# A change to a kernel

A Trainium2 kernel in raw Bass. Each change is traced through the code before it is run; then its result is given, and at the end why.

## The inputs

The reference program's inputs, by name, type and shape:

~~~text
L0_attn_hidden_states: float32 [1, 2048, 512]
L0_attn_w_in: float32 [1284, 512]
L0_attn_conv_w: float32 [768, 4]
L0_attn_conv_b: float32 [768]
L0_attn_A_log: float32 [4]
L0_attn_D: float32 [4]
L0_attn_dt_bias: float32 [4]
L0_attn_w_out: float32 [512, 512]
L0_attn_ln1_w: float32 [512]
L0_attn_ln2_w: float32 [512]
L0_attn_gate_w: float32 [1792, 512]
L0_attn_up_w: float32 [1792, 512]
L0_attn_down_w: float32 [512, 1792]
L0_ffn_qweight: int32 [512, 512]
L0_ffn_scales: float32 [512, 8]
L0_ffn_zeros: float32 [512, 8]
L0_ffn_lora_A: float32 [16, 512]
L0_ffn_lora_B: float32 [512, 16]
L0_ffn_bias: float32 [512]
~~~

## The kernel

This version passes the check below. Parts that the changes do not touch are left out, as marked.

~~~python
import itertools
from contextlib import ExitStack
import concourse.bass as bass
from concourse import mybir
ALU = mybir.AluOpType
ACT = mybir.ActivationFunctionType
F32 = mybir.dt.float32
F16 = mybir.dt.float16
BF16 = mybir.dt.bfloat16
I32 = mybir.dt.int32
AX_X = mybir.AxisListType.X
P = 128
EPS = 1e-5
ACT_SCALE = 2.0 ** 9
# ... lines 15 to 19 left out
N_WARM = 9
K_CS = 80
N_SP = 16
PARTS = ((0, 0), (0, 1), (1, 0))
def build(nc, x_in, w_in_t, conv_w, conv_b, a_log, d_skip, dt_bias, w_out_t, ln1_w, ln2_w,
          gate_t, up_t, down_t, q_t, scales_t, zeros_t, lora_a, lora_b_t, bias, out):
    T, DM = x_in.shape
    KB = DM // P
# ... lines 28 to 36 stand in the diff
    ST = 512
    NS = T // ST
    CH = ST // P
    NCH = T // P
    PAIR = 2 * P
# ... lines 42 to 46 left out
    with ctx:
        def sb(name, shape, dt=F32):
            return ctx.enter_context(nc.sbuf_tensor(name, shape, dt))
        def sem(name):
            return ctx.enter_context(nc.semaphore(name))
# ... lines 52 to 54 left out
        raw_gu = sb("raw_gu", [P, 2, KB, PAIR])
        raw_d = sb("raw_d", [P, 2, DM])
        xs = sb("xs", [P, NCH, DM])
# ... lines 58 to 63 left out
        xbc, szs = ([t[:, b * ST:(b + n) * ST].rearrange("p (b t) -> p b t", b=n) for t in (stage, raw)]
# ... lines 65 to 72 left out
        x_t = sb("x_t", [P, CH, DM])
        x_half = x_t[:, :, :].rearrange("p j n -> p (j n)").bitcast(F16)
        w_gu = [x_half[:, 2048 * p:2048 * (p + 1)].rearrange("p (g k n) -> p g k n", g=2, k=KB) for p in range(2)]
        n0 = sb("n0", [P, DM])
# ... lines 77 to 79 left out
        n0_p, hn_p, h2n_p = (sb(name, [P, 2, DM], F16) for name in ("n0_p", "hn_p", "h2n_p"))
        x2 = sb("x2", [P, 2, DM])
        junk = sb("junk", [P, DM], BF16)
        pre = sb("pre", [P, 2, ST + NTAP - 1])
        hist = sb("hist", [P, CB, NTAP - 1])
        th = sb("th", [P, 2, ST])
        tm = sb("tm", [P, 2, 2, P])
        Ld = sb("Ld", [P, H, P])
        S = sb("S", [P, 2, H, P])
# ... lines 89 to 116 left out
        d_tmps = [x2[:, 0, :], x2[:, 1, :], n0[:, :]]
        early = h2[:, :, :, :].rearrange("p a k t -> p (a k) t").bitcast(F32)
# ... lines 119 to 124 stand in the diff
        cT_all = raw_gu[:, :, :, :].rearrange("p g k n -> p (g k n)").bitcast(F16)
        cT = [cT_all[:, 1024 * s:1024 * (s + 1)].rearrange("p (a k t) -> p a k t", a=2, k=KB) for s in range(NC)]
        o_t = [x_t[:, s, :] for s in range(NC)]
# ... lines 128 to 130 left out
        ident = sb("ident", [P, P])
# ... lines 132 to 137 left out
        cw = sb("cw", [P, CB, NTAP])
        cb = sb("cb", [P, CB])
        al = sb("al", [P, H])
        dsk = sb("dsk", [P, H])
        dtb = sb("dtb", [P, H])
        ln1 = sb("ln1", [P, KB])
# ... lines 144 to 153 left out
        d_f = sb("d_f", [P, 1])
        d_i = sb("d_i", [P, 1])
        d_ih = sb("d_ih", [P, 1])
# ... lines 157 to 168 left out
        st6 = sb("st6", [P, 2, 6])
# ... lines 170 to 181 left out
        a_neg = sb("a_neg", [P, H])
# ... lines 183 to 187 left out
        B_P = (0, 1, 2)
# ... lines 189 to 204 left out
        def bank(b):
            return PS[:, b, :]
        def heads(b):
            return PS[:, b, :].rearrange("p (h q) -> p h q", h=H)
        def chunk_of(t, c):
            return t[:, bass.ds(c, 1), :].rearrange("p o n -> p (o n)")
# ... lines 211 to 217 stand in the diff
        s_acc = [sem(f"s_acc{k}") for k in range(3)]
        s_xb = [sem(f"s_xb{k}") for k in range(2)]
# ... lines 220 to 235 stand in the diff
            sem(n) for n in "e_Ld e_wv e_ecs e_G e_S e_SD e_cs_cut e_cs_b".split())
        e_Cdec, e_xds, e_Y, e_y, e_dstate, e_state, e_n1, e_wo = (
            sem(n) for n in "e_Cdec e_xds e_Y e_y e_dstate e_state e_n1 e_wo".split())
        e_x2, e_ssq, e_ms, e_rms2, e_h2_hi, e_h2_lo = (
            sem(n) for n in "e_x2 e_ssq e_ms e_rms2 e_h2_hi e_h2_lo".split())
        e_h2T, e_ncs, e_gu, e_tanh_g, e_silu_g, e_gated, e_gated_hi = (
            sem(n) for n in "e_h2T e_ncs e_gu e_tanh_g e_silu_g e_gated e_gated_hi".split())
        e_T, e_thi, e_tlo, e_norm, e_sadd, e_add, e_dn, e_ev, e_p1, = (
            sem(n) for n in "e_T e_thi e_tlo e_norm e_sadd e_add e_dn e_ev e_p1 ".split())
        e_gated_lo, e_down, e_acc, e_w_gu0, e_w_gu1d, e_w_hi, e_fold, e_mk = (
            sem(n) for n in "e_gated_lo e_down e_acc e_w_gu0 e_w_gu1d e_w_hi e_fold e_mk".split())
        e_scx, e_wscale, e_dsx, e_descale, e_c_var, e_c_rstd, e_c_scale = (
            sem(n) for n in "e_scx e_wscale e_dsx e_descale e_c_var e_c_rstd e_c_scale".split())
# ... lines 249 to 255 stand in the diff
            PLAN[key] = b, freed[b]
            freed[b] = done
        def put_proj(i, q):
# ... lines 259 to 266 stand in the diff
                put(("f", c + 2 * CH), (e_x1, c + 2 * CH + 1))
            if c == 2 * CH + 2:
                put(("mx", 0), (e_wscale, 1))
# ... lines 270 to 333 left out
        def _(sp_):
# ... lines 335 to 338 left out
            def load_q(k):
                sp_.dma_start(q_raw[:, k, :], q_v[:, k, :]).then_inc(s_q[k], 16)
            load_x(0, 0)
            load_q(0)
            sp_.wait_ge(e_wzero, 1)
            sp_.dma_start(sc[0:NG, :], scales_t).then_inc(s_la, 16)
            sp_.wait_ge(e_wzero, 2)
            sp_.dma_start(w_rows[R_LORA:R_LORA + RANK, :], lora_b_t).then_inc(s_la, 16)
            load_q(1)
            load_x(1, 1)
            sp_.dma_start(hb[:, :], bias.broadcast_to([P, DM])).then_inc(s_hb, 16)
            load_q(2)
            load_q(3)
            load_x(2, 2)
            load_x(3, 3)
# ... lines 354 to 360 stand in the diff
            sp_.dma_start(ln2[:, :], ln2_w).then_inc(s_small, 16)
            gate_v = gate_t.rearrange("(k p) f -> p k f", p=P)
            up_v = up_t.rearrange("(k p) f -> p k f", p=P)
            def load_pair(p):
                cols = bass.ds(p * PAIR, PAIR)
                if p > 1:
                    sp_.wait_ge(e_w_gu1d, p * 2 - 1)
                sp_.dma_start(raw_gu[:, 0, :, :], gate_v[:, :, cols]).then_inc(s_raw, 16)
                sp_.dma_start(raw_gu[:, 1, :, :], up_v[:, :, cols]).then_inc(s_raw, 16)
                if p > 1:
                    sp_.wait_ge(e_w_gu1d, p * 2)
                sp_.dma_start(raw_d[:, :, :], down_t[cols, :].rearrange("(b p) n -> p b n", p=P)).then_inc(s_raw, 16)
            def across(dst, src, done):
# ... lines 374 to 380 stand in the diff
                sp_.wait_ge(e_hn_lo, c + 1)
                across(tokens_of(h2, c), hn_parts(c), s_h1[c] if c < CH else s_hT)
            def t2(c):
                sp_.wait_ge(e_h2_lo, c + 1)
                sp_.wait_ge(e_proj, (c // CH + 1) * NPL)
                across(tokens_of(h2, c), h2n_p[:, :, :], s_h2T)
            def next_x(c):
# ... lines 388 to 404 stand in the diff
                    t0(a + 1)
                if c == 3 * CH + 1:
                    sp_.wait_ge(e_w_gu1d, 2)
# ... lines 408 to 416 left out
            def c_t(c):
                sp_.wait_ge(e_cn_lo, c + 1)
                if c >= NC:
                    sp_.wait_ge(e_cffn, c - NC + 1)
# ... lines 421 to 431 left out
        def _(po):
# ... lines 433 to 441 left out
            def ln0(c, j):
                po.wait_ge(e_x_var, c + 1)
                rsqrt(r0[:, c:c + 1], mv0[:, c, 2:3]).then_inc(e_x_rstd, 1)
                po.wait_ge(e_x_rstd, c + 1)
                shift(b0[:, c:c + 1], r0[:, c:c + 1], mv0[:, c, 0:1]).then_inc(e_x_scale, 1)
            def xb(c, j):
                po.wait_ge(e_n0_hi, c + 1)
                if c >= 2:
                    po.wait_ge(*biased(c - 2))
                po.dma_start(x_t[:, j, :], hb[:, :], accum_op=ALU.add).then_inc(s_xb[c % 2], 16)
            def ln1_chain(c, j):
                po.wait_ge(e_x1_var, c + 1)
                rsqrt(r1[:, c, :], mv1[:, c, 2:4]).then_inc(e_rms1, 1)
                po.wait_ge(e_rms1, c + 1)
                shift(b1[:, c, :], r1[:, c, :], mv1[:, c, 0:1]).then_inc(e_hn_scale, 1)
            def scan_c(c, j):
# ... lines 458 to 461 left out
                po.tensor_tensor(xbc[s][:, 2:CB, cols], xbc[s][:, 2:CB, cols], ecs[:, j % 2, :, :], ALU.mult).then_inc(e_Cdec, 1)
            def scan_d(c, j):
                po.wait_ge(e_S, c + 1)
                chain(po.affine_select(out=S[:, j % 2, :, :], in_=S[:, j % 2, :, :], compare_op=ALU.is_ge, fill=0.0,
                                       base=0, pattern=[[0, H], [1, P]], channel_multiplier=-1))
                po.tensor_tensor(S[:, j % 2, :, :], S[:, j % 2, :, :], d_diag[:, :, :], ALU.add).then_inc(e_SD, 1)
            def rms2(c, j):
                po.wait_ge(e_ssq, c + 1)
                po.tensor_scalar(ms[:, c:c + 1], ssq[:, c:c + 1], DOWN / DM, EPS * DOWN, ALU.mult, ALU.add).then_inc(e_ms, 1)
# ... lines 471 to 473 left out
                po.dma_start(chunk_of(xs, c), x2[:, j % 2, :], accum_op=ALU.add).then_inc(s_acc[c % 2], 16)
            rows = sel_rows[0:R_LORA, :].rearrange("p (k r) -> p k r", k=KB)
            po.memset(sel_rows[32:64, :], 0.0).then_inc(e_szero, 1)
            chain(po.memset(rows, float(RANK)))
            chain(po.affine_select(out=rows, in_=rows, compare_op=ALU.is_ge, fill=0.0,
# ... lines 479 to 491 stand in the diff
                                   base=0, pattern=[[1, P]], channel_multiplier=-1))
            ln0(1, 1)
            po.wait_ge(s_hb, 16)
# ... lines 495 to 497 left out
            xb(1, 1)
            ln0(3, 3)
            xb(2, 2)
# ... lines 501 to 525 stand in the diff
            ln0(8, 0)
            xb(8, 0)
            ln1_chain(7, 3)
# ... lines 529 to 557 left out
            def t_op(q, n):
                t1, t3, t2_, t4 = (t_sum(q, r_) for r_ in range(4))
                def whole(dst, low, odd):
                    chain(po.tensor_tensor(dst, t_part(q, 0, low, odd), t_part(q, 1, low, odd), ALU.add))
                if n == 0:
# ... lines 563 to 569 stand in the diff
                elif n == 1:
                    t_ready(q, T3)
                    whole(t3, 0, 1)
                elif n == 2:
                    po.tensor_tensor(t1, t3, t1, ALU.subtract).then_inc(e_T, 1)
# ... lines 575 to 580 left out
                elif n == 5:
                    po.wait_ge(e_T, 4 * q + 2)
                    po.tensor_tensor(t2_, t2_, t1, ALU.subtract).then_inc(e_T, 1)
# ... lines 584 to 589 left out
            def s_adds(p):
                base = (p - 1) * 4
# ... lines 592 to 631 left out
            def c_bias(c):
                po.wait_ge(e_cn_hi, c + 1)
                po.tensor_tensor(chunk_of(xs, c), chunk_of(xs, c), hb[:, :], ALU.add).then_inc(e_c_bias, 1)
# ... lines 635 to 648 left out
                    c_norm(c + NC, c % NC)
        @block.scalar
# ... lines 651 to 663 stand in the diff
                ac.wait_ge(e_n0_tr, c + 1)
                if c - 1 > 0:
                    ac.wait_ge(e_ffn, c - 1)
                ac.activation(nT32[c % 2].rearrange("p k t -> p (k t)"), bank(B_TA), ACT.Copy).then_inc(e_n0T, 1)
            def hi1(c, j):
                ac.wait_ge(e_hn_scale, c + 1)
                if c > CH:
                    ac.wait_ge(s_hT, (c - CH) * 16)
                elif c == CH:
                    ac.wait_ge(s_h1[CH - 1], 16)
                elif c == CH - 1:
                    ac.wait_ge(s_h1[0], 16)
                if 2 <= c < CH:
                    ac.wait_ge(e_hn_lo, c - 1)
                for dst in (hn_of(c), hn_parts(c)[:, 0, :]):
                    last = ac.activation(dst, chunk_of(xs, c), ACT.Identity, scale=r1[:, c, 1:2], bias=b1[:, c, 1:2])
                last.then_inc(e_hn_hi, 1)
# ... lines 681 to 703 left out
            def scan_decay(c, j):
# ... lines 705 to 713 left out
                ac.activation(Ld[:, :, :], Ld[:, :, :], ACT.Exp, scale=-1.0).then_inc(e_Ld, 1)
# ... lines 715 to 720 left out
            def hi_gu(x):
                for g in range(2):
                    last = ac.activation(w_gu[0][:, g, :, x * P:(x + 1) * P], raw_gu[:, g, :, x * P:(x + 1) * P], ACT.Copy, scale=sw3[:, g:g + 1])
                return last
# ... lines 725 to 736 stand in the diff
                ac.activation(pre[:, w, NTAP - 1:], src, ACT.Copy)
                last = ac.activation(xbc[i % 2][:, b, :], src, ACT.Identity, scale=cw[:, b, NTAP - 1:NTAP], bias=cb[:, b:b + 1])
                last.then_inc(e_conv, 1)
                ac.wait_ge(e_conv, i * CB + (b + 1))
                ac.activation(hist[:, b, :], pre[:, w, ST:], ACT.Copy).then_inc(e_hist, 1)
# ... lines 742 to 748 stand in the diff
                    ac.wait_ge(e_sz, i * ZB + h)
                ac.wait_ge(e_proj, i * NPL + CB + h + 1)
                ac.activation(th[:, 1, :], bank(PLAN["proj", i, CB + h][0]), ACT.Tanh, scale=d_ih[:, :]).then_inc(e_tanh_z, 1)
            def sp_exp(i):
                ac.wait_ge(e_sp_neg, i + 1)
                ac.activation(sp[:, 2, :], sp[:, 1, :], ACT.Exp).then_inc(e_sp_exp, 1)
# ... lines 755 to 772 left out
            def step(c):
# ... lines 774 to 815 left out
                if c == 2 * CH + 2:
                    cut_a()
# ... lines 818 to 849 stand in the diff
                scan1(0, 0)
                scan_decay(0, 0)
                hi1(7, 3)
# ... lines 853 to 856 left out
                ac.activation(stage[:, :].bitcast(BF16)[:, k * NPROJ:(k + 1) * NPROJ], raw_in[:, k, :], ACT.Abs, accum_out=mxk[:, k:k + 1]).then_inc(e_wsum, 1)
# ... lines 858 to 872 stand in the diff
            w_in_sum(1)
            tc0(3)
# ... lines 875 to 883 stand in the diff
            def dn_hi(p):
                ac.activation(w_dn[p % 2][:, 0, :, :], raw_d[:, :, :], ACT.Copy, scale=sw3[:, 2:3]).then_inc(e_w_hi, 1)
# ... lines 886 to 1069 left out
        def _(ve):
# ... lines 1071 to 1075 left out
            def link(ins, s, count):
                ins.then_inc(s, 1)
                ve.wait_ge(s, count)
# ... lines 1079 to 1099 left out
            def prep0(c, j):
                ve.wait_ge(s_x[j], (c * 1 + (CH - j)) * (16 // CH))
                stats(x_t[:, j, :], mv0[:, c, :], st6[:, 0, :], e_x_bn, c * 2, e_x_var)
# ... lines 1103 to 1123 left out
            def ffn_scale():
                max_all(0)
                power_of_two(pw[:, 0:1], sw[:, 0:1], mxa[:, 0:1], chain)
                ve.sem_inc(e_scale, 1)
                chain(ve.tensor_scalar(d_f[:, :], pw[:, 0:1], 0.5 * 2.0 ** -W_TOP / ACT_SCALE, None, ALU.mult))
            def ffn_lo():
                for k in range(KB):
                    ve.wait_ge(e_fhi, k + 1)
# ... lines 1132 to 1138 stand in the diff
            def w_in_scale():
                max_all(1)
                power_of_two(pw[:, 1:2], sw[:, 1:2], mxa[:, 1:2], chain)
                chain(ve.tensor_scalar(lsw[:, :], ln1[:, :], sw[:, 1:2], None, ALU.mult))
                ve.sem_inc(e_scale, 1)
# ... lines 1144 to 1150 stand in the diff
                chain(ve.tensor_scalar(a_all[:, :].rearrange("p (c h) -> p c h", c=CH),
                                       a_neg[:, :].unsqueeze(1).broadcast_to([P, CH, H]), -1.0, None, ALU.mult))
                ve.sem_inc(e_small, 1)
            def w_in_lo(n):
                ve.wait_ge(e_whi, n + 1)
                piece = W_IN_PIECES[n]
                for k in range(KB):
                    last = ve.scalar_tensor_tensor(w_in[1][:, k, piece], raw_in[:, k, piece], lsw[:, k:k + 1], w_in[0][:, k, piece],
                                                   ALU.mult, ALU.subtract)
                last.then_inc(e_wlo, 1)
            def lo(pair_, src):
                return ve.tensor_tensor(pair_[:, 1, :], src, pair_[:, 0, :], ALU.subtract)
            def lo0(c, j):
                ve.wait_ge(e_n0_hi, c + 1)
                lo(n0_p, n0[:, :]).then_inc(e_n0_lo, 1)
            def lo1(c, j):
                ve.wait_ge(e_hn_hi, c + 1)
                lo(hn_parts(c), hn_of(c)).then_inc(e_hn_lo, 1)
            def lo2(c):
                ve.wait_ge(e_h2_hi, c + 1)
                ve.scalar_tensor_tensor(h2n_p[:, 1, :], x2[:, c % 2, :], r2[:, c:c + 1], h2n_p[:, 0, :],
                                        ALU.mult, ALU.subtract).then_inc(e_h2_lo, 1)
# ... lines 1173 to 1179 stand in the diff
                base = i * 3
                rows = PS[:, B_TB, ROW_AT:ROW_AT + P]
# ... lines 1182 to 1185 left out
                elif k == 1:
                    ve.wait_ge(e_cs_cut, base + 1)
                    ve.tensor_tensor(cs_r[0:3 * NT, :], rows[0:3 * NT], cs_b[0:3 * NT, :], ALU.subtract).then_inc(e_cs_cut, 1)
                elif k == 2:
                    ve.wait_ge(e_cs_cut, base + 2)
                    ve.tensor_copy(cs_b[0:3 * NT, :], cs_r[0:3 * NT, :]).then_inc(e_cs_cut, 1)
                else:
                    ve.wait_ge(e_cs_cut, base + 3)
# ... lines 1194 to 1208 left out
            def gate_y(c, j):
                cols = slice(j * P, (j + 1) * P)
                ve.wait_ge(e_Y, c + 1)
                if j == 0:
                    ve.wait_ge(e_sz, (c // CH + 1) * ZB)
                y = szs[(c // CH) % 2][:, :, cols]
                ve.scalar_tensor_tensor(y, heads(B_YT), d_ih[:, :], y, ALU.mult, ALU.mult).then_inc(e_y, 1)
# ... lines 1216 to 1223 left out
            def residual2(c, j):
# ... lines 1225 to 1227 left out
                    ve.wait_ge(*x2_added(c - 2))
                ve.tensor_tensor(x2[:, j % 2, :], n1[:, :], bank(PLAN["w", c][0]), ALU.add).then_inc(e_x2, 1)
# ... lines 1230 to 1236 stand in the diff
                    ins = ve.scalar_tensor_tensor(xbc[i % 2][:, b, :], pre[:, w, k:k + ST], cw[:, b, k:k + 1], xbc[i % 2][:, b, :],
                                                  ALU.mult, ALU.add)
                    ins.then_inc(e_tapx if k < NTAP - 2 else e_taps, 1)
                    if beside is not None:
                        softplus(i, beside + k)
            def silu(i, b):
                ve.wait_ge(e_tanh, i * CB + (b + 1))
                ve.scalar_tensor_tensor(xbc[i % 2][:, b, :], th[:, 0, :], 1.0, xbc[i % 2][:, b, :], ALU.add, ALU.mult).then_inc(e_xbc, 1)
            def silu_z(i, h):
                ve.wait_ge(e_tanh_z, i * ZB + (h + 1))
                ve.scalar_tensor_tensor(szs[i % 2][:, h, :], th[:, 1, :], 1.0, bank(PLAN["proj", i, CB + h][0]), ALU.add, ALU.mult).then_inc(e_sz, 1)
# ... lines 1248 to 1319 left out
            def softplus(i, k):
                base = i * N_SP
                v, m, u, s1, s2, q = (sp[:, n, :] for n in range(6))
                def rep(t):
                    return t[:, :].unsqueeze(1).broadcast_to([P, CH, H])
                def four(t):
                    return t.rearrange("p (c h) -> p c h", c=CH)
                if k == 0:
                    ve.wait_ge(e_dt_mm, i + 1)
                    ve.scalar_tensor_tensor(four(v), four(PS[:, B_TB, DT_AT:DT_AT + NT]), d_i[:, :], rep(dtb), ALU.mult, ALU.add).then_inc(e_spx, 1)
                elif k == 1:
                    ve.wait_ge(e_spx, base + 1)
                    ve.tensor_scalar(m, v, -1.0, None, ALU.mult).then_inc(e_spx, 1)
                elif k == 2:
                    ve.wait_ge(e_spx, base + 2)
                    ve.tensor_tensor(m, m, v, ALU.min).then_inc(e_sp_neg, 1)
                elif k == 3:
                    ve.wait_ge(e_sp_exp, i + 1)
                    ve.tensor_scalar(s1, u, 2.0, None, ALU.add).then_inc(e_spx, 1)
                elif k == 4:
                    ve.wait_ge(e_spx, base + 3)
                    ve.reciprocal(s2, s1).then_inc(e_spx, 1)
                elif k == 5:
                    ve.wait_ge(e_spx, base + 4)
                    ve.tensor_tensor(s1, u, s2, ALU.mult).then_inc(e_spx, 1)
                elif k == 6:
                    ve.wait_ge(e_spx, base + 5)
                    ve.tensor_tensor(s2, s1, s1, ALU.mult).then_inc(e_spx, 1)
                elif k == 7:
                    ve.wait_ge(e_spx, base + 6)
                    ve.tensor_scalar(q, s2, 1.0 / 15, None, ALU.mult).then_inc(e_spx, 1)
                elif k < 14:
                    ve.wait_ge(e_spx, base + (k - 1))
                    ve.scalar_tensor_tensor(q, q, 1.0 / (13 - 2 * (k - 8)), s2, ALU.add, ALU.mult).then_inc(e_spx, 1)
                elif k == 14:
                    ve.wait_ge(e_spx, base + 13)
                    ve.scalar_tensor_tensor(q, q, 1.0, s1, ALU.add, ALU.mult).then_inc(e_spx, 1)
                elif k == 15:
                    ve.tensor_scalar(v, v, 0.0, None, ALU.max).then_inc(e_spx, 1)
                elif k == 16:
                    ve.wait_ge(e_spx, base + 15)
                    ve.scalar_tensor_tensor(dt[:, i % 2, :], q, 2.0, v, ALU.mult, ALU.add).then_inc(e_spx, 1)
                else:
                    ve.wait_ge(e_spx, base + N_SP)
                    ve.tensor_tensor(dA[:, :, 0:NT], *(t.unsqueeze(1).broadcast_to([P, 3, NT]) for t in (dt[:, i % 2, :], a_all[:, :])),
                                     ALU.mult).then_inc(e_dA, 1)
            def slot_a(i, q, beside=None):
                if q < CB:
                    taps(i, q, beside)
                else:
                    silu_z(i, q - CB)
            def slot_b(i, q):
# ... lines 1372 to 1407 stand in the diff
                silu(0, 5)
                lo1(6, 2)
                lo0(8, 0)
                silu_z(0, 1)
                cut_decay(0, 0)
                cut_decay(0, 1)
# ... lines 1414 to 1420 stand in the diff
                silu_z(0, 3)
                lo1(7, 3)
# ... lines 1423 to 1515 left out
            prep0(3, 3)
            ffn_max()
            x1_stats(0, 0, B_P[0])
# ... lines 1519 to 1537 stand in the diff
                link(ve.tensor_scalar(d_tmp[:, :], pw3[:, 0:1], pw3[:, 1:2], pw3[:, 2:3], ALU.mult, ALU.mult), e_dsx, p + 1)
                ve.tensor_scalar(d_d[:, p % 3:p % 3 + 1], d_tmp[:, :], 0.5 * back * back / GATED_SCALE * 2.0 ** -W_TOP, None, ALU.mult).then_inc(e_descale, 1)
            def gate_up(p, n):
                s = n
                w = n % 2
                if n == 0:
                    ve.wait_ge(e_hist, NS * CB)
                ve.wait_ge(e_tanh_g, s + 1)
                link(ve.scalar_tensor_tensor(gt[:, w, :], gt[:, w, :], 1.0, bank(gu_bank(p, n, 0)), ALU.add, ALU.mult), e_silu_g, s + 1)
                ve.scalar_tensor_tensor(gp[:, w, :], gt[:, w, :], GATED_SCALE, bank(gu_bank(p, n, 1)), ALU.mult, ALU.mult).then_inc(e_gated, 1)
# ... lines 1548 to 1576 left out
            def unit(m):
                p, n, k = UNITS[m][0], m % 4, m % 2
                base = 7 * m
# ... lines 1580 to 1685 left out
        def _(pe):
# ... lines 1687 to 1691 left out
            def ffn_parts(k):
                s_, z = W_BANKS[k % 2]
                cols = slice(k * P, (k + 1) * P)
                if k >= 2:
                    pe.wait_ge(e_wf, k - 1)
                pe.matmul(bank(s_), sel_rows[:, cols], sc[:, :], start=True, stop=True)
                if k == 0:
                    pe.wait_ge(e_zs, 1)
# ... lines 1700 to 1708 stand in the diff
                b, freed = PLAN["proj", i, q]
                at = DI + q * P if q < CB else (q - CB) * P
                tokens = slice(i * ST, (i + 1) * ST)
# ... lines 1712 to 1720 left out
                pe.wait_ge(*freed)
                product(bank(b), lambda a, b, k: w_in[b][:, k, at:at + P], lambda a, b, k: h2T[a][:, k, tokens], KB).then_inc(e_proj, 1)
# ... lines 1723 to 1792 left out
            def w(c):
                b, freed = PLAN["w", c]
# ... lines 1795 to 1797 left out
                pe.wait_ge(e_y, c + 1)
                pe.wait_ge(*freed)
# ... lines 1800 to 1820 stand in the diff
                s1_bc(0)
            def bound_turn(p):
                pe.wait_ge(e_max, 2 + p + 1)
                if p < 2:
                    pe.wait_ge(*PLAN["mx", p][1])
# ... lines 1826 to 1830 left out
                pe.transpose(PS[0:3, b, 0:P], mx3[:, :], ident[:, :]).then_inc(e_maxT, 1)
# ... lines 1832 to 1865 left out
            def keep_warm(n):
                for _ in range(n):
                    pe.matmul(bank(B_SS), junk[:, 0:P], junk[:, :], start=True, stop=True)
            def first_t0(c):
                pe.wait_ge(e_n0_hi, c + 1)
                if c > 0:
                    pe.wait_ge(e_n0T, c)
                for k in range(KB):
                    last = pe.transpose(PS[:, B_TA, k * P:(k + 1) * P], n0[:, k * P:(k + 1) * P], ident[:, :])
                last.then_inc(e_n0_tr, 1)
            def first_f(c):
                pe.wait_ge(e_n0T, c + 1)
                if c - 1 > 0:
                    pe.wait_ge(e_x1, c - 1)
                for k in range(KB):
                    if c == 0:
                        pe.wait_ge(e_wf, k + 1)
                    last = pe.matmul(bank(B_P[c % 2]), nT32[c % 2][:, k, :], wf[:, k, :], start=k == 0, stop=k == KB - 1)
                last.then_inc(e_ffn, 1)
            def max_turn(n):
                pe.wait_ge(e_max, n + 1)
                pe.transpose(PS[0:1, B_MAX, MAX_AT[n]:MAX_AT[n] + P], mx[:, n:n + 1], ident[:, :]).then_inc(e_maxT, 1)
# ... lines 1888 to 1890 left out
            pe.wait_ge(e_zero, 1)
# ... lines 1892 to 1901 stand in the diff
            ffn_parts(3)
            first_f(0)
            first_t0(2)
            first_f(1)
            max_turn(0)
            first_t0(3)
# ... lines 1908 to 1917 stand in the diff
                k = order_of(p)[n]
# ... lines 1919 to 1925 left out
                if n < EARLY_GU:
                    for g in range(2):
                        pe.wait_ge(*PLAN["gu", n, g][1])
# ... lines 1929 to 2052 left out
def kernel(L0_attn_hidden_states, L0_attn_w_in, L0_attn_conv_w, L0_attn_conv_b, L0_attn_A_log, L0_attn_D,
# ... lines 2054 to 2058 left out
    x = np.asarray(L0_attn_hidden_states)
    def columns(v):
        return np.asarray(v).reshape(-1, P).T
# ... lines 2062 to 2068 stand in the diff
        "dt_bias": np.asarray(L0_attn_dt_bias).reshape(1, -1),
        "w_out_t": np.asarray(L0_attn_w_out).T,
# ... lines 2071 to 2089 left out
~~~

## The check

Each version is built for the chip and then run in the instruction-level simulator with its race detector on. The run must end, and the outputs must be finite and agree with the reference within bounds. A version can fail by a data race, a semaphore race, a deadlock, NaN or inf, wrong values, a read of memory that it has not written, or a refusal by the build. The simulator fills memory that was never written with NaN and refuses most reads of bytes that still belong to an earlier tile. The race detector takes semaphore waits and drains, with what follows from them, as order. Queue order serves between TensorE's matmuls and transposes, except in the row-tile case below; on another engine it does not order a compute instruction's write after an earlier compute instruction's read, whatever the distance. It also counts as data races, when nothing orders them, two engines on one PSUM bank and 32-partition quadrant, reads included; two matmuls from different row tiles of one tiling mode into one bank and quadrant; and two Pool instructions in which different Q7 cores both read or both write the same 16 partitions, the cores being counted from each operand's start partition. A wait on an engine's compute instruction covers its earlier compute instructions. Most reads of SBUF or PSUM bytes last written under another tensor's name are refused, padding included.

## Change 1, to the kernel above

~~~diff
--- before.py
+++ after.py
@@ -28,9 +28,9 @@
     NPROJ = w_in_t.shape[1]
     H = a_log.shape[1]
     DI = w_out_t.shape[0]
-    CONV = conv_w.shape[0]
-    CB = CONV // P
-    NTAP = conv_w.shape[1]
+    CB = conv_b.shape[1]
+    NTAP = conv_w.shape[1] // CB
+    CONV = CB * P
     ZB = DI // P
     INTER = gate_t.shape[1]
     RANK = lora_a.shape[0]
@@ -119,6 +119,10 @@
         q_raw = early.bitcast(I32)[:, 0:KB, DM:2 * DM]
         wf = early[:, KB:2 * KB, DM:2 * DM]
         NG = zeros_t.shape[0]
+        NF = CH + 2
+        NPC = 3
+        B_CONV = (4, 6, 7)
+        dw = raw_gu[:, :, :, :].rearrange("p g k n -> p (g k n)")[:, 0:NPC * NTAP * P].rearrange("p (b t q) -> p b t q", b=NPC, t=NTAP)
         R_LORA = 32
         zt, sc, w_rows, sel_rows = (early[:, n, 0:DM] for n in range(4))
         nT32 = [n_T[:, 2 * s * KB * P:2 * (s + 1) * KB * P].bitcast(F32).rearrange("p (k t) -> p k t", k=KB) for s in range(2)]
@@ -211,7 +215,7 @@
         def tokens_of(t, c):
             return t[:, :, :, bass.ds(c * P, P)]
         s_x = [sem(f"s_x{j}") for j in range(CH)]
-        s_q = [sem(f"s_q{k}") for k in range(KB)]; s_la = sem("s_la"); s_small = sem("s_small"); s_hb = sem("s_hb"); s_ln1 = sem("s_ln1"); s_alog = sem("s_alog")
+        s_q = [sem(f"s_q{k}") for k in range(KB)]; s_la = sem("s_la"); s_small = sem("s_small"); s_hb = sem("s_hb"); s_head = sem("s_head")
         s_win = [sem(f"s_win{k}") for k in range(KB)]; s_wout = sem("s_wout"); s_raw = sem("s_raw")
         s_o = [sem(f"s_o{k}") for k in range(NC)]
         s_n0T = sem("s_n0T"); s_hT = sem("s_hT"); s_h1 = [sem(f"s_h1{c}") for c in range(CH)]; s_h2T = sem("s_h2T")
@@ -220,16 +224,16 @@
         s_cT = [sem(f"s_cT{k}") for k in range(NC)]
         e_const = sem("e_const"); e_parts = sem("e_parts")
         e_max = sem("e_max"); e_maxT = sem("e_maxT"); e_max1 = sem("e_max1"); e_all = sem("e_all"); e_wsum = sem("e_wsum"); e_scale = sem("e_scale"); e_whi = sem("e_whi"); e_wlo = sem("e_wlo"); e_small = sem("e_small"); e_fhi = sem("e_fhi"); e_flo = sem("e_flo")
-        e_id = sem("e_id"); e_zero = sem("e_zero"); e_wzero = sem("e_wzero"); e_szero = sem("e_szero"); e_zs = sem("e_zs")
-        e_aexp = sem("e_aexp"); e_sel = sem("e_sel"); e_wf = sem("e_wf"); e_dve = sem("e_dve"); e_pool = sem("e_pool")
+        e_tab = sem("e_tab"); e_zero = sem("e_zero"); e_wzero = sem("e_wzero"); e_szero = sem("e_szero"); e_zs = sem("e_zs")
+        e_aexp = sem("e_aexp"); e_wf = sem("e_wf"); e_dve = sem("e_dve"); e_pool = sem("e_pool")
         e_x_bn, e_x_var, e_x_rstd, e_x_scale, e_n0_hi, e_n0_lo, e_n0_tr = (
             sem(n) for n in "e_x_bn e_x_var e_x_rstd e_x_scale e_n0_hi e_n0_lo e_n0_tr".split())
         e_n0T, e_ffn, e_x1, e_x1_bn, e_x1_var, e_rms1, e_hn_scale = (
             sem(n) for n in "e_n0T e_ffn e_x1 e_x1_bn e_x1_var e_rms1 e_hn_scale".split())
         e_hn_hi, e_hn_lo, e_proj, e_conv, e_hist = (
             sem(n) for n in "e_hn_hi e_hn_lo e_proj e_conv e_hist".split())
-        e_tapx, e_taps, e_tanh, e_xbc, e_tanh_z, e_sz, e_dt_mm, e_spx = (
-            sem(n) for n in "e_tapx e_taps e_tanh e_xbc e_tanh_z e_sz e_dt_mm e_spx".split())
+        e_tapx, e_taps, e_tanh, e_xbc, e_tanh_z, e_sz, e_dt_mm, e_spx, e_dw, e_cv = (
+            sem(n) for n in "e_tapx e_taps e_tanh e_xbc e_tanh_z e_sz e_dt_mm e_spx e_dw e_cv".split())
         e_sp_neg, e_sp_exp, e_dA, e_cs_col, e_xB_tr, e_xB_T, e_cs, e_gap = (
             sem(n) for n in "e_sp_neg e_sp_exp e_dA e_cs_col e_xB_tr e_xB_T e_cs e_gap".split())
         e_Ld, e_wv, e_ecs, e_G, e_S, e_SD, e_cs_cut, e_cs_b = (
@@ -249,7 +253,7 @@
         e_cn_hi, e_cn_lo, e_cffn, e_c_bias, e_out, e_c_bn = (
             sem(n) for n in "e_cn_hi e_cn_lo e_cffn e_c_bias e_out e_c_bn".split())
         PLAN = {}
-        freed = {B_P[0]: (e_x1, 3), B_P[1]: (e_x1, 4), B_P[2]: (e_n0T, 4)}
+        freed = {B_P[0]: (e_x1, NF - 1), B_P[1]: (e_x1, NF), B_P[2]: (e_n0T, NF)}
         turn = itertools.cycle((B_P[2], B_P[0], B_P[1]))
         def put(key, done, b=None):
             b = next(turn) if b is None else b
@@ -259,8 +263,9 @@
             put(("proj", i, q), (e_conv, i * CB + q + 1) if q < CB else (e_sz, i * ZB + q - CB + 1))
         for q in range(NPL):
             put_proj(0, q)
-            if q in (1, 3, 5, 7):
-                put(("f", CH + q // 2), (e_x1, CH + q // 2 + 1))
+            if q in (3, 5):
+                c = NF + (q - 3) // 2
+                put(("f", c), (e_x1, c + 1))
         for c in range(NCH):
             i, j = divmod(c, CH)
             if c + 2 * CH < NCH:
@@ -354,7 +359,6 @@
             for k in range(KB):
                 sp_.dma_start(raw_in[:, k, :], w_in_v[:, k, :]).then_inc(s_win[k], 16)
             sp_.dma_start(w_out[:, :, :], w_out_t.rearrange("(h p) n -> p h n", p=P)).then_inc(s_wout, 16)
-            sp_.dma_start(cw[:, :, :], conv_w.rearrange("(b p) t -> p b t", p=P)).then_inc(s_small, 16)
             sp_.dma_start(cb[:, :], conv_b).then_inc(s_small, 16)
             sp_.dma_start(dsk[:, :], d_skip.broadcast_to([P, H])).then_inc(s_small, 16)
             sp_.dma_start(dtb[:, :], dt_bias.broadcast_to([P, H])).then_inc(s_small, 16)
@@ -374,7 +378,7 @@
                 out_ = dst.rearrange("p a k t -> p (a k) t")
                 sp_.dma_start_transpose(out_, src.rearrange("p a n -> p (a n)")).then_inc(done, 16)
             def t0(c):
-                sp_.wait_ge(e_n0_lo, c - CH + 1)
+                sp_.wait_ge(e_n0_lo, c - NF + 1)
                 sp_.wait_ge(e_ffn, c - 1)
                 across(nT[c % 2], n0_p[:, :, :], s_n0T)
             def t1(c):
@@ -388,17 +392,21 @@
                 if c + CH < NCH:
                     sp_.wait_ge(e_x1, c + 1)
                     load_x(c + CH, c % CH)
-            load_pair(0)
-            for c in range(CH):
-                next_x(c)
-                t1(c)
-            t0(CH)
-            t0(CH + 1)
+            next_x(0)
+            next_x(1)
+            t1(0)
+            next_x(2)
+            t1(1)
+            next_x(3)
+            t1(2)
+            t1(3)
             for c in range(CH, 2 * CH):
                 t1(c)
                 next_x(c)
                 if c + 2 <= 2 * CH:
                     t0(c + 2)
+            sp_.wait_ge(e_cv, NPC)
+            load_pair(0)
             for c in range(NCH):
                 a = c + 2 * CH
                 if a + 1 < NCH:
@@ -479,13 +487,13 @@
                                    base=0, pattern=[[P, KB], [1, P]], channel_multiplier=-GROUP))
             chain(po.affine_select(out=rows, in_=rows, compare_op=ALU.is_ge, fill=0.0,
                                    base=GROUP - 1, pattern=[[-P, KB], [-1, P]], channel_multiplier=GROUP))
-            po.sem_inc(e_sel, 1)
+            po.sem_inc(e_tab, 1)
             chain(po.memset(mhalf[:, :], -0.5))
             chain(po.memset(ones3[:, :], 1.0))
             chain(po.memset(ident[:, :], 0.0))
             chain(po.affine_select(out=ident[:, :], in_=ident[:, :], compare_op=ALU.not_equal, fill=1.0,
                                    base=0, pattern=[[-1, P]], channel_multiplier=1))
-            po.sem_inc(e_id, 1)
+            po.sem_inc(e_tab, 1)
             ln0(0, 0)
             chain(po.memset(tri[:, :], 1.0))
             chain(po.affine_select(out=tri[:, :], in_=tri[:, :], compare_op=ALU.is_ge, fill=0.0,
@@ -501,25 +509,25 @@
             ln1_chain(0, 0)
             xb(3, 3)
             ln1_chain(1, 1)
+            ln0(4, 0)
             chain(po.memset(sel_f[:, :], 0.0))
             for n in range(3):
                 chain(po.affine_select(out=sel_f[:, :], in_=sel_f[:, :], compare_op=ALU.not_equal, fill=1.0,
                                        base=-2 * NT * n, pattern=[[-1, NT]], channel_multiplier=1))
             ln1_chain(2, 2)
+            xb(4, 0)
             chain(po.tensor_copy(sel_b[:, :], sel_f[:, :]))
             po.sem_inc(e_const, 1)
             ln1_chain(3, 3)
-            po.wait_ge(s_small, 16 * 5)
+            ln0(5, 1)
+            xb(5, 1)
+            po.wait_ge(s_small, 16 * 4)
             for h in range(H):
                 chain(po.tensor_scalar(d_diag[:, h, :], ident[:, :], dsk[:, h:h + 1], None, ALU.mult))
-            ln0(4, 0)
-            ln0(5, 1)
-            xb(4, 0)
-            xb(5, 1)
             ln1_chain(4, 0)
+            ln1_chain(5, 1)
             ln0(6, 2)
             xb(6, 2)
-            ln1_chain(5, 1)
             ln0(7, 3)
             xb(7, 3)
             ln1_chain(6, 2)
@@ -563,7 +571,7 @@
                     po.wait_ge(s_h2T, T_SEEN[q] * 16)
                     if q == 0:
                         po.wait_ge(e_hn_lo, NCH)
-                        po.wait_ge(s_n0T, (NCH - CH) * 16)
+                        po.wait_ge(s_n0T, (NCH - NF) * 16)
                         po.wait_ge(s_hT, (NCH - CH) * 16)
                     t_ready(q, T1)
                     whole(t1, 0, 0)
@@ -651,13 +659,13 @@
         def _(ac):
             def hi0(c, j):
                 ac.wait_ge(e_x_scale, c + 1)
-                if 0 < c <= CH:
+                if 0 < c <= NF:
                     ac.wait_ge(e_n0_tr, c)
-                if c == CH:
+                if c == NF:
                     ac.wait_ge(s_h1[1], 16)
-                elif c > CH:
-                    ac.wait_ge(s_n0T, (c - CH) * 16)
-                for dst in ((n0[:, :],) if c < CH else (n0[:, :], n0_p[:, 0, :])):
+                elif c > NF:
+                    ac.wait_ge(s_n0T, (c - NF) * 16)
+                for dst in ((n0[:, :],) if c < NF else (n0[:, :], n0_p[:, 0, :])):
                     last = ac.activation(dst, x_t[:, j, :], ACT.Identity, scale=r0[:, c:c + 1], bias=b0[:, c:c + 1])
                 last.then_inc(e_n0_hi, 1)
             def tc0(c):
@@ -725,12 +733,36 @@
             def cut_a():
                 ac.wait_ge(e_wscale, 1)
                 hi_gu(0).then_inc(e_w_hi, 1)
+            def pre_free(n):
+                if n >= NPC + 2:
+                    ac.wait_ge(e_taps, n - 1 - NPC)
+                elif n >= 2:
+                    ac.wait_ge(e_cv, n - 1)
+            def taps_done(n):
+                return (e_cv, n + 1) if n < NPC else (e_taps, n + 1 - NPC)
+            def build_dw(b):
+                for k in range(NTAP):
+                    last = ac.activation(dw[:, b, k, :], ident[:, :], ACT.Copy, scale=cw[:, b, k:k + 1])
+                last.then_inc(e_dw, 1)
+            def conv_pre(b):
+                w = b % 2
+                ac.wait_ge(e_proj, b + 1)
+                pre_free(b)
+                ac.activation(pre[:, w, 0:NTAP - 1], hist[:, b, :], ACT.Copy)
+                ac.activation(pre[:, w, NTAP - 1:], bank(PLAN["proj", 0, b][0]), ACT.Copy).then_inc(e_conv, 1)
+                ac.wait_ge(e_conv, b + 1)
+                ac.activation(hist[:, b, :], pre[:, w, ST:], ACT.Copy).then_inc(e_hist, 1)
+            def conv_post(b):
+                ac.wait_ge(*taps_done(b))
+                ac.activation(xbc[0][:, b, :], bank(B_CONV[b]), ACT.Identity, scale=d_ih[:, :], bias=cb[:, b:b + 1])
+                if b > 0:
+                    ac.wait_ge(e_xbc, b)
+                ac.activation(th[:, 0, :], bank(B_CONV[b]), ACT.Tanh, scale=d_ih[:, :], bias=cb[:, b:b + 1]).then_inc(e_tanh, 1)
             def conv(i, b):
                 w = b % 2
                 src = bank(PLAN["proj", i, b][0])
                 ac.wait_ge(e_proj, i * NPL + b + 1)
-                if i * CB + (b - 1) > 0:
-                    ac.wait_ge(e_taps, i * CB + (b - 1))
+                pre_free(i * CB + b)
                 if i > 0:
                     ac.wait_ge(e_hist, i * CB + (b + 1 - CB))
                 ac.activation(pre[:, w, 0:NTAP - 1], hist[:, b, :], ACT.Copy)
@@ -742,7 +774,7 @@
             def tanh(i, b):
                 if i * CB + b > 0:
                     ac.wait_ge(e_xbc, i * CB + b)
-                ac.wait_ge(e_taps, i * CB + (b + 1))
+                ac.wait_ge(*taps_done(i * CB + b))
                 ac.activation(th[:, 0, :], xbc[i % 2][:, b, :], ACT.Tanh).then_inc(e_tanh, 1)
             def tanh_z(i, h):
                 if i * ZB + h > 0:
@@ -818,32 +850,30 @@
                 if c == 2 * CH + 3:
                     cut_b()
             def prologue():
-                hi0(4, 0)
+                conv_pre(0)
+                hi1(4, 0)
                 for k in range(KB):
                     ac.activation(w_ffn[0][:, k, :], wf[:, k, :], ACT.Copy, scale=sw[:, 0:1]).then_inc(e_fhi, 1)
+                conv_pre(1)
+                hi0(6, 2)
                 ac.wait_ge(e_small, 1)
-                conv(0, 0)
-                hi0(5, 1)
-                conv(0, 1)
+                conv_post(0)
+                conv_pre(2)
                 w_in_hi(W_IN_PIECES[2])
                 sp_exp(0)
-                tanh(0, 0)
-                conv(0, 2)
-                tanh(0, 1)
-                hi1(4, 0)
-                hi0(6, 2)
+                hi1(5, 1)
+                conv_post(1)
+                hi0(7, 3)
                 conv(0, 3)
-                tanh(0, 2)
+                conv_post(2)
                 conv(0, 4)
                 tanh(0, 3)
-                hi1(5, 1)
-                hi0(7, 3)
+                hi1(6, 2)
                 conv(0, 5)
                 tanh(0, 4)
+                hi0(8, 0)
                 tanh_z(0, 0)
                 tanh(0, 5)
-                hi1(6, 2)
-                hi0(8, 0)
                 tanh_z(0, 1)
                 tanh_z(0, 2)
                 scan_ecs(0, 0)
@@ -858,15 +888,20 @@
             ac.dma_start(zt[0:NG, :], zeros_t).then_inc(s_la, 16)
             ac.wait_ge(e_szero, 1)
             ac.dma_start(sel_rows[R_LORA:R_LORA + RANK, :], lora_a).then_inc(s_la, 16)
-            ac.dma_start(al[:, :], a_log.broadcast_to([P, H])).then_inc(s_alog, 16)
-            ac.dma_start(ln1[:, :], ln1_w).then_inc(s_ln1, 16)
+            ac.dma_start(al[:, :], a_log.broadcast_to([P, H])).then_inc(s_head, 16)
+            ac.dma_start(ln1[:, :], ln1_w).then_inc(s_head, 16)
+            ac.dma_start(cw[:, :, :], conv_w.rearrange("p (b t) -> p b t", b=CB)).then_inc(s_head, 16)
             hi0(0, 0)
-            ac.wait_ge(s_alog, 16)
-            ac.activation(a_neg[:, :], al[:, :], ACT.Exp).then_inc(e_aexp, 1)
             tc0(0)
             hi0(1, 1)
             tc0(1)
+            ac.wait_ge(s_head, 48)
+            ac.activation(a_neg[:, :], al[:, :], ACT.Exp).then_inc(e_aexp, 1)
+            ac.wait_ge(e_tab, 2)
+            build_dw(0)
             hi0(2, 2)
+            build_dw(1)
+            build_dw(2)
             tc0(2)
             w_in_sum(0)
             hi0(3, 3)
@@ -875,9 +910,13 @@
             hi1(0, 0)
             w_in_sum(2)
             hi1(1, 1)
+            hi0(4, 0)
             w_in_sum(3)
+            tc0(4)
             hi1(2, 2)
+            hi0(5, 1)
             hi1(3, 3)
+            tc0(5)
             ac.wait_ge(e_scale, 2)
             w_in_hi(W_IN_PIECES[0])
             w_in_hi(W_IN_PIECES[1])
@@ -1132,7 +1171,7 @@
                     ve.scalar_tensor_tensor(w_ffn[1][:, k, :], wf[:, k, :], sw[:, 0:1], w_ffn[0][:, k, :],
                                             ALU.mult, ALU.subtract).then_inc(e_flo, 1)
             def w_in_bound():
-                ve.wait_ge(s_ln1, 16)
+                ve.wait_ge(s_head, 48)
                 ve.wait_ge(e_wsum, KB)
                 chain(ve.tensor_tensor(mxk[:, :], mxk[:, :], ln1[:, :], ALU.mult))
                 ve.tensor_reduce(mx[:, 1:2], mxk[:, :], AX_X, ALU.max, apply_absolute_value=True).then_inc(e_max, 1)
@@ -1144,7 +1183,8 @@
             def small_scales():
                 chain(ve.tensor_scalar(d_i[:, :], pw[:, 1:2], 2.0 ** -W_TOP / ACT_SCALE, None, ALU.mult))
                 chain(ve.tensor_scalar(d_ih[:, :], d_i[:, :], 0.5, None, ALU.mult))
-                ve.wait_ge(s_small, 16 * 5)
+                ve.wait_ge(s_small, 16 * 4)
+                ve.wait_ge(e_dw, NPC)
                 chain(ve.tensor_scalar(cw[:, :, :], cw[:, :, :], d_ih[:, :], None, ALU.mult))
                 chain(ve.tensor_scalar(cb[:, :], cb[:, :], 0.5, None, ALU.mult))
                 ve.wait_ge(e_aexp, 1)
@@ -1173,7 +1213,7 @@
             def x1_stats(c, j, b):
                 ve.wait_ge(e_ffn, c + 1)
                 ve.wait_ge(*biased(c))
-                link(ve.scalar_tensor_tensor(chunk_of(xs, c), bank(b), 0.5 / ACT_SCALE if c < CH else d_f[:, :], x_t[:, j, :], ALU.mult, ALU.add),
+                link(ve.scalar_tensor_tensor(chunk_of(xs, c), bank(b), 0.5 / ACT_SCALE if c < NF else d_f[:, :], x_t[:, j, :], ALU.mult, ALU.add),
                      e_x1, c + 1)
                 stats(chunk_of(xs, c), mv1[:, c, :], st6[:, 1, :], e_x1_bn, c * 2, e_x1_var)
             def cut_decay(i, k):
@@ -1230,7 +1270,7 @@
             def taps(i, b, beside=None):
                 w = b % 2
                 ve.wait_ge(e_conv, i * CB + (b + 1))
-                base = (i * CB + b) * 2
+                base = (i * CB + b - NPC) * 2
                 for k in range(NTAP - 1):
                     if k > 0:
                         ve.wait_ge(e_tapx, base + k)
@@ -1372,36 +1412,27 @@
                 if q < CB:
                     silu(i, q)
             def prologue():
-                lo0(4, 0)
+                lo1(4, 0)
                 ffn_lo()
-                prep0(5, 1)
-                taps(0, 0)
-                lo0(5, 1)
-                x1_stats(4, 0, PLAN["f", 4][0])
+                prep0(7, 3)
                 softplus(0, 0)
                 softplus(0, 1)
                 softplus(0, 2)
-                taps(0, 1)
+                lo0(6, 2)
                 silu(0, 0)
-                prep0(6, 2)
-                x1_stats(5, 1, PLAN["f", 5][0])
-                taps(0, 2, 3)
+                w_in_lo(2)
+                lo1(5, 1)
                 silu(0, 1)
-                lo1(4, 0)
-                lo0(6, 2)
-                w_in_lo(2)
-                prep0(7, 3)
-                taps(0, 3, 6)
+                taps(0, 3, 3)
+                x1_stats(6, 2, PLAN["f", 6][0])
+                lo0(7, 3)
                 silu(0, 2)
-                taps(0, 4, 9)
+                taps(0, 4, 6)
                 silu(0, 3)
-                lo1(5, 1)
-                lo0(7, 3)
-                x1_stats(6, 2, PLAN["f", 6][0])
-                taps(0, 5, 12)
-                softplus(0, 15)
-                softplus(0, 16)
-                softplus(0, 17)
+                taps(0, 5, 9)
+                for k in range(12, 18):
+                    softplus(0, k)
+                x1_stats(7, 3, PLAN["f", 7][0])
                 silu(0, 4)
                 prep0(8, 0)
                 silu_z(0, 0)
@@ -1414,7 +1445,6 @@
                 cut_decay(0, 2)
                 cut_decay(0, 3)
                 silu_z(0, 2)
-                x1_stats(7, 3, PLAN["f", 7][0])
                 prep0(9, 1)
                 weights(0, 0)
                 scan1(0, 0)
@@ -1519,19 +1549,23 @@
             max_row(0)
             x1_stats(1, 1, B_P[1])
             lo1(0, 0)
-            ffn_scale()
+            prep0(4, 0)
             x1_stats(2, 2, B_P[0])
             lo1(1, 1)
+            x1_stats(3, 3, B_P[1])
+            ffn_scale()
             w_in_bound()
-            x1_stats(3, 3, B_P[1])
+            prep0(5, 1)
+            lo1(2, 2)
             max_row(1)
-            lo1(2, 2)
             w_in_scale()
             lo1(3, 3)
-            prep0(4, 0)
             w_in_lo(0)
+            x1_stats(4, 0, B_P[0])
             small_scales()
             w_in_lo(1)
+            x1_stats(5, 1, B_P[1])
+            prep0(6, 2)
             def descale(p):
                 back = 2.0 ** -W_TOP / ACT_SCALE
                 ve.tensor_scalar(dgh[:, p % 2:p % 2 + 1], pw3[:, 0:1], 0.5 * back, None, ALU.mult)
@@ -1700,9 +1734,9 @@
                 pe.matmul(bank(z), sel_rows[:, cols], w_rows[:, :], start=True, stop=True).then_inc(e_parts, 1)
             def f(c):
                 b, freed = PLAN["f", c]
-                if c == CH:
+                if c == NF:
                     pe.wait_ge(e_flo, KB)
-                pe.wait_ge(s_n0T, (c - CH + 1) * 16)
+                pe.wait_ge(s_n0T, (c - NF + 1) * 16)
                 pe.wait_ge(*freed)
                 product(bank(b), lambda a, b, k: nT[c % 2][:, a, k, :], lambda a, b, k: w_ffn[b][:, k, :], KB).then_inc(e_ffn, 1)
             def proj(i, q):
@@ -1800,21 +1834,29 @@
                 for h in range(H):
                     last = pe.matmul(bank(b), y[:, h, (c % CH) * P:(c % CH + 1) * P], w_out[:, h, :], start=h == 0, stop=h == H - 1)
                 last.then_inc(e_wo, 1)
+            def conv_taps(b):
+                if b == 0:
+                    pe.wait_ge(e_dw, NPC)
+                pe.wait_ge(e_conv, b + 1)
+                for k in range(NTAP):
+                    last = pe.matmul(bank(B_CONV[b]), dw[:, b, k, :], pre[:, b % 2, k:k + ST], start=k == 0, stop=k == NTAP - 1)
+                last.then_inc(e_cv, 1)
             def prologue():
                 proj(0, 0)
                 proj(0, 1)
                 steps(0)
-                f(4)
+                conv_taps(0)
                 proj(0, 2)
+                conv_taps(1)
                 proj(0, 3)
-                f(5)
+                conv_taps(2)
+                f(6)
                 proj(0, 4)
                 proj(0, 5)
-                f(6)
+                f(7)
                 proj(0, 6)
                 proj(0, 7)
                 csm(0)
-                f(7)
                 proj(0, 8)
                 s1(0)
                 proj(0, 9)
@@ -1892,10 +1934,10 @@
             keep_warm(N_WARM)
             pe.wait_ge(s_la, 64)
             pe.wait_ge(e_wzero, 3)
-            pe.wait_ge(e_sel, 1)
+            pe.wait_ge(e_tab, 1)
             ffn_parts(0)
             ffn_parts(1)
-            pe.wait_ge(e_id, 1)
+            pe.wait_ge(e_tab, 2)
             first_t0(0)
             ffn_parts(2)
             first_t0(1)
@@ -1908,10 +1950,13 @@
             first_f(2)
             max_spread(0)
             first_f(3)
+            first_t0(4)
             max_turn(1)
-            keep_warm(2 * N_WARM)
+            first_f(4)
             max_spread(1)
-            keep_warm(2 * N_WARM)
+            first_t0(5)
+            first_f(5)
+            keep_warm(N_WARM)
             pe.wait_ge(e_const, 1)
             prologue()
             def gate_up(p, n):
@@ -2062,7 +2107,7 @@
     arrays = {
         "x_in": x.reshape(-1, x.shape[-1]),
         "w_in_t": np.asarray(L0_attn_w_in).T,
-        "conv_w": np.asarray(L0_attn_conv_w),
+        "conv_w": np.asarray(L0_attn_conv_w).reshape(-1, P, 4).transpose(1, 0, 2).reshape(P, -1),
         "conv_b": columns(L0_attn_conv_b),
         "a_log": np.asarray(L0_attn_A_log).reshape(1, -1),
         "d_skip": np.asarray(L0_attn_D).reshape(1, -1),
~~~

### Trace

1. The diff, in order.
- Shapes: `CB = conv_b.shape[1]`, `NTAP = conv_w.shape[1] // CB`.
- New `NF = CH + 2`, `NPC = 3`, `B_CONV = (4, 6, 7)`, and `dw` inside `raw_gu`.
- `s_ln1`/`s_alog` become `s_head`, and `e_id`/`e_sel` become `e_tab`. `e_dw` and `e_cv` are new.
- PLAN: starting `freed` counts, and f(6), f(7) after q 3 and 5.
- SP: the `cw` load goes, `t0` counts from NF, x loads interleave with `t1`, and `load_pair(0)` goes behind `e_cv`.
- Pool: `ln0`, `xb` and chain order, `s_small` 64, `s_n0T` total.
- ACT: `hi0` thresholds, `pre_free`, `build_dw`, `conv_pre`, `conv_post`, order.
- DVE: `s_head`, `e_dw`, tap base, order.
- PE: `f`, `conv_taps`, chunks 4 and 5 in fp32, order.
- Host: `conv_w` layout.

2. Shapes. `w_gu` takes 2048 fp16 as g=2, k=KB, n=256, so KB=4 and DM=512. `raw_gu` holds 2·4·256 = 2048 fp32 per partition, and `dw` needs 3·4·128 = 1536. The host makes `[p, b*4+t]`, which `"p (b t) -> p b t"` unpacks into `cw`. With CB=6, `columns` gives `conv_b` shape [128, 6] and NTAP = 24/6 = 4. These fit.

3. Merged semaphores. `s_head` receives three DMAs and every wait asks 48, the whole, so no partial sum can satisfy it. The Trainium skill's DMA page warns that two DMAs in flight on one semaphore can pass an intermediate threshold early; no intermediate threshold is used. `s_small` now has `cb`, `dsk`, `dtb`, `ln2`: 64, as waited. `e_tab` rises twice from Pool alone, 1 after `rows` and 2 after `ident`, and the waits match.

4. `dw` contents. ACT waits `s_head` 48 and `e_tab` 2, then writes diagonals from `ident` and raw `cw`. DVE rescales `cw` in place. Could it do so too early? `ve.wait_ge(e_dw, NPC)` stands before it. PE waits `e_dw` 3. `load_pair(0)` overwrites the storage after `e_cv` 3, when the last diagonal has been read. Same tensor name, so the reads are of written bytes.

5. Arithmetic. Previously blocks used `cw·d_ih` and `cb·0.5`. Now PSUM holds the raw four-tap sum, including k=3 as `pre[:, w, 3:515]`, and `conv_post` applies `scale=d_ih` and the halved `cb`. Both are ready behind `e_small` 1, waited before `conv_post(0)`. Equal values. Output is 512 fp32, one bank; operands are both fp32 in SBUF.

6. `pre` slots. n=2 waits `e_cv` 1 (user 0), n=3 `e_cv` 2 (user 1), n=4 `e_cv` 3 (user 2). n=5 waits `e_taps` 1 (block 3), and n=6 `e_taps` 2 (block 4). Does the ACT `hist` read of slot n race the ACT write of n+2? Block n+1 waits its own `e_conv`, which covers the earlier `hist` copy. Tap base is 0 at n=3 and 6 at i=1, b=0; each block adds two `e_tapx`, so counts agree. The initial fill of `hist` is in omitted lines; the first read now sits ahead of the `e_small` wait, but `e_scale` 2, `e_tab` 2 and `e_proj` 1 come before it.

7. `th` and `xbc`. `conv_post(1)` waits `e_xbc` 1 before rewriting `th`; `conv_post(2)` waits 2; `tanh(0,3)` waits `e_xbc` 3 and `e_taps` 1. `silu` waits `e_tanh`, which also covers the preceding `xbc` write.

8. Projection banks. The cycle gives q0→2, q1→0, q2→1, q3→2, f6→0, q4→1, q5→2, f7→0, q6→1, q7→2, q8→0, q9→1. PE issues in that order. q0 waits `e_n0T` 6, q1 `e_x1` 5, q2 `e_x1` 6. f6 waits `e_conv` 2, f7 `e_x1` 7, q8 `e_x1` 8. Each names the last reader.

9. Banks 4, 6, 7. Earlier setup readers on DVE finish before `e_scale` 2, which ACT passes before the `e_conv` that `conv_taps` waits for. Later: `proj(0,7)` waits `e_conv` 6, an ACT increment after `conv_post(2)`, and `csm`, `s1` follow it. The one remaining question is `steps(0)`, whose dt result DVE reads from `B_TB` beside `conv_taps`. The number of `B_TB` is left out, so a collision is neither shown nor excluded.

10. n0 path. `hi0(4)` and `hi0(5)` write only fp32 `n0`, after `e_n0_tr` 4 and 5. `tc0(4)`, `tc0(5)` wait `e_ffn` 3 and 4 before reusing the `nT32` slots. `hi0(6)` waits `e_n0_tr` 6 and `s_h1[1]`; `hi0(7)` waits `s_n0T` 16, which follows `lo0(6)`. `t0(6)` waits `e_n0_lo` 1 and `e_ffn` 5, `t0(7)` 2 and 6. `x1_stats` uses the unscaled constant for c<6, matching fp32 `wf`.

11. Deadlock before the prologue. DVE runs `prep0(4)` after `e_x1` 2, and SP has loaded chunk 4 behind `e_x1` 1. Pool `ln0(4)` needs only `e_x1_var` 2 ahead of it. ACT `hi0(4)`, `w_in_sum(3)`, `tc0(4)` then run. `w_in_bound` needs `e_wsum` 4, which ACT gives before `tc0(4)`; `prep0(5)` follows and Pool `ln0(5)` needs `e_x1_var` 4, already made by `x1_stats(3)`. `lo1(2)` needs `hi1(2)`, ahead of `hi0(5)`. PE `max_turn(1)`, `first_f(4)`, `max_spread(1)`, `first_t0(5)` follow, then `tc0(5)`, `first_f(5)`. No cycle.

12. Deadlock in the prologue. `conv_pre(0)` frees `conv_taps(0)`; `conv_pre(2)` needs `e_cv` 1 and proj 2. `lo1(4)` lets SP pass `t1(4)` to `t0(6)`, which also needs `lo0(6)`; DVE reaches it after `softplus(0,2)`, fed by `steps(0)`. `hi1(5)` needs `s_hT` 16 from `t1(4)`. `silu(0,1)` needs `conv_post(1)`, after `hi1(5)`. `f(6)` needs `e_flo` 4 and feeds `x1_stats(6)`. `hi1(6)` needs `xb(7)` and thus `hi0(7)`, placed before it. `f(7)` needs `lo0(7)`, placed before `silu(0,2)`. `hi0(8)` needs `prep0(8)`, after `silu(0,4)`, whose tanh precedes `hi0(8)`. `load_pair(0)` waits on `e_cv` 3, long reached by `t1(7)`.

13. Forecast. No certain fault appears. The riskiest new access is PE writing banks 4, 6, 7 in the prologue. The `e_conv` waits close it against older readers and `proj(0,7)`'s `e_conv` 6 against later writers; the unseen `B_TB` number is the residual doubt. A pass is expected.

Verdict before the run: it passes the check (chance of passing: 80 in 100).

### Result

The version passed the check. It also gave the right result on a Trainium2 chip.

## Why change 1 passed

A near version failed with a data race:

~~~text
RaceCondition: Single-core race (core 0)
READ(st6) without proper synchronization with prior op WRITE(st6) which is DVE instruction #167, but this READ is only synchronized with DVE instructions through #164.
Prior Instruction I-3460 : DVE BNStats wait:S[s_x0]>=48 out=[dt.float32@st6_set:[[12, 128], [1, 6]]] in=[dt.float32@x_t_set:[[2048, 128], [1, 512]]]  update:S[e_x_bn]++1
Current Instruction I-3462 : DVE BNStatsAggregate wait:S[e_x_bn]>=17 out=[dt.float32@mv0_set+24:[[48, 128], [1, 2]]] in=[dt.float32@st6_set:[[12, 128], [1, 6]]]  update:S[e_x_bn]++1
~~~

From that version to this one:

~~~diff
--- before.py
+++ after.py
@@ -572,5 +572,5 @@
                     if q == 0:
                         po.wait_ge(e_hn_lo, NCH)
-                        po.wait_ge(s_n0T, (NCH - CH) * 16)
+                        po.wait_ge(s_n0T, (NCH - NF) * 16)
                         po.wait_ge(s_hT, (NCH - CH) * 16)
                     t_ready(q, T1)
@@ -1436,6 +1436,4 @@
                 silu(0, 4)
                 prep0(8, 0)
-                silu(0, 4)
-                prep0(8, 0)
                 silu_z(0, 0)
                 silu(0, 5)
~~~

The most fragile part of this change is the re-dealt DVE order. Its waits are absolute counts, so each call must run exactly once. `prep0` passes `c * 2` as the base for `e_x_bn`. The message shows two increments per call, one from BNStats and one from BNStatsAggregate. Chunks 0 to 7 leave the count at 16. The single `prep0(8, 0)` raises it to 17 with BNStats, and the aggregate's `e_x_bn>=17` then proves that `st6` is written.

The near version repeats `silu(0, 4)` and `prep0(8, 0)`. The first `prep0(8, 0)` ends at 18, so in the repeat the aggregate's wait for 17 is already met before its own BNStats has completed. That is the reported pair, I-3460 writing `st6` and I-3462 reading it. `S[s_x0]>=48` fits chunk 8: (8 + 4) · 4 = 48.

The code sets the count and the message names the missing order. The Trainium skill's VectorE page agrees that the DRAIN does not make a same-engine read after write safe. The near version on a chip: not run.

In the convolution, `pre_free` keeps each `pre` slot until its matmuls or taps are done. `ve.wait_ge(e_dw, NPC)` holds the `cw` rescale until the diagonals are built.

The trace in hindsight. The forecast was right. Steps 6 to 8 carried it: slot, tap and bank counts recount correctly. Step 11 has one false phrase, "needs only `e_x1_var` 2 ahead of it": `xb(3, 3)`, also ahead, waits for `e_n0_hi` 4; no cycle follows. The trace never counted `e_x_bn`, nor the final `s_n0T` wait: `t0` runs for chunks 6 to 15, ten times, matching `(NCH - NF) * 16` = 160. Step 6 left the `hist` fill to omitted lines. Step 9 rested on left-out lines for the setup banks and left `B_TB` open. The pass settles these doubts for the checker; the chip run gave the right result.

To carry over. When calls are re-dealt in a hand-ordered engine list whose semaphore waits are absolute counts, check that each call appears exactly once and that its base equals the increments made before it. A repeated call finds its waits already met, and a wait meant for the call's own increment, like the aggregate's here, no longer orders what follows it.
